# A change to a kernel

A Trainium2 kernel in raw Bass. Each change is traced through the code before it is run; then its result is given, and at the end why.

## The inputs

The reference program's inputs, by name, type and shape:

~~~text
x: float32 [12500, 64]
src: int32 [212500]
dst: int32 [212500]
edge_attr_32: float32 [212500, 32]
edge_type_200: int32 [212500]
L0_gnn_r: float32 [200, 64]
L0_gnn_W: float32 [64, 64]
L1_gnn_W1: float32 [64, 160]
L1_gnn_b1: float32 [64]
L1_gnn_W2: float32 [64, 64]
L1_gnn_b2: float32 [64]
L1_gnn_w_ih: float32 [192, 64]
L1_gnn_w_hh: float32 [192, 64]
L1_gnn_b_ih: float32 [192]
L1_gnn_b_hh: float32 [192]
L2_gnn_W1: float32 [64, 128]
L2_gnn_b1: float32 [128]
L2_gnn_W2: float32 [128, 64]
L2_gnn_b2: float32 [64]
L2_gnn_eps: float32 [1]
L3_gnn_W_l: float32 [64, 64]
L3_gnn_b_l: float32 [64]
L3_gnn_W_r: float32 [64, 64]
~~~

## The kernel

This version passes the check below. Parts that the changes do not touch are left out, as marked.

~~~python
from contextlib import ExitStack
import concourse.bass as bass
from concourse import mybir
ALU = mybir.AluOpType
ACT = mybir.ActivationFunctionType
AX_X = mybir.AxisListType.X
F32 = mybir.dt.float32
BF16 = mybir.dt.bfloat16
I32 = mybir.dt.int32
P = 128
N_NODES = 12500
N_EDGES = 212500
# ... lines 13 to 15 left out
J = 104
# ... lines 17 to 19 left out
GROUPS = J // JG
# ... lines 21 to 23 left out
ST = K * P
SUPERS = -(-N_EDGES // ST)
SUPERS += SUPERS % 2
HALF = SUPERS // 2
# ... lines 28 to 42 left out
PACK = 2 * P
W = 80
ENDS = W + EDGE_F + 1
BASE_MAX = NP - P
EPS = 1e-5
RING = 4
TURNS = SUPERS // RING
LANDED = 16 * K
LAST_TILES = -(-N_EDGES // P) - (SUPERS - 1) * K
WORD = 4
GPS = 8
DSTEP = WORD * GPS
# ... lines 55 to 61 stand in the diff
PIECES = 8
PIECE_ENDS = (0, 12, 24, 36, 48, 60, 72, 85, JU)
HP = 13
RD = 4
UNITS_A = BLOCKS - 1
TURNS_A = 2 * UNITS_A
FIRST_A = TURNS - TURNS_A
TURNS_R = 1
FIRST_STEP = (FIRST_A - TURNS_R) * RING
JQ = 4
assert ENDS <= P and W % 16 == 0 and all((y * (1024 // (W // 16) + 1)) >> 10 == 16 * y // W for y in range(NP // 16))
# ... lines 73 to 79 stand in the diff
    if not (isinstance(value, int) and value <= 0):
        eng.wait_ge(sem, value)
# ... lines 82 to 92 left out
def gnn_kernel(nc, x_in, src_steps, src_rows, dst_rows, src_cols, dst_cols, edge_t, w0bd, w1ab, w1c, w2x, wihx, whx,
               w21, b21, w22, b22, eps_in, wl3, wr3b, out):
    with ExitStack() as ctx:
        def sb(c, name, shape, dt=F32):
            return c.enter_context(nc.sbuf_tensor(name, shape, dt))
        def psum(c, name, shape, dt=F32):
            return c.enter_context(nc.psum_tensor(name, shape, dt))
        def lasting_sem(name):
            return ctx.enter_context(nc.semaphore(name))
        stage_sems = []
        def sem(name):
            stage_sems.append(nc.alloc_semaphore(name=name))
            return stage_sems[-1]
# ... lines 106 to 109 left out
        u_tab = nc.dram_tensor("u_tab", [NP, F], F32).ap()
        dinv_tab = nc.dram_tensor("dinv_tab", [J, P], F32).ap()
        a_tab = nc.dram_tensor("a_tab", [NP, F], F32).ap()
        b_tab = nc.dram_tensor("b_tab", [NP, F], F32).ap()
        h2_tab = nc.dram_tensor("h2_tab", [NP, F], F32).ap()
        h3_tab = nc.dram_tensor("h3_tab", [NP, F], F32).ap()
        sorted_tab = nc.dram_tensor("sorted_tab", [SORTED_ROWS, ROW], F32).ap()
# ... lines 117 to 123 stand in the diff
            return tab[0:NP, :].rearrange("(j p) f -> p j f", p=P)
        x_nm = sb(ctx, "x_nm", [P, J, F])
# ... lines 126 to 135 left out
        ident = sb(ctx, "ident", [P, P])
# ... lines 137 to 154 left out
        def hold(eng, semaphore, value):
            if not (isinstance(value, int) and value <= 0):
                eng.wait_ge(semaphore, value)
                eng.sem_inc(passed, 1)
# ... lines 159 to 167 left out
        class Norm:
# ... lines 169 to 178 left out
            def center(self, dve, c):
                st, cc = self.st, self.chunks[c]
                width = cc.stop - cc.start
# ... lines 182 to 185 left out
            def variance(self, dve, c):
                st, cc = self.st, self.chunks[c]
                dve.wait_ge(squared, self.chunks_before + c + 1)
                width = cc.stop - cc.start
                self.small(dve, dve.tensor_reduce(st[:, 2, cc], self.sq[:, c % 2, 0:width, :], AX_X, ALU.add))
                dve.tensor_scalar(st[:, 3, cc], st[:, 2, cc], 1.0 / F, EPS, ALU.mult, ALU.add).then_inc(var_ready, 1)
            def rescale(self, dve, c):
                st, cc = self.st, self.chunks[c]
                width = cc.stop - cc.start
                dve.wait_ge(rooted, self.chunks_before + c + 1)
                self.small(dve, dve.reciprocal(st[:, 1, cc], st[:, 4, cc]))
                dve.scalar_tensor_tensor(out=h_nm[:, cc, :], in0=h_nm[:, cc, :], scalar=0.0,
                                         in1=st[:, 1, cc, None].to_broadcast([P, width, F]), op0=ALU.max,
                                         op1=ALU.mult).then_inc(normed, 1)
            def square(self, act, c):
                cc = self.chunks[c]
# ... lines 202 to 206 left out
            def root(self, act, c):
                cc = self.chunks[c]
                act.wait_ge(var_ready, self.chunks_before + c + 1)
                nc.scalar.activation(self.st[:, 4, cc], self.st[:, 3, cc], ACT.Sqrt).then_inc(rooted, 1)
            def store(self, sp, table):
                for c, cc in enumerate(self.chunks):
                    sp.wait_ge(normed, self.chunks_before + c + 1)
                    sp.dma_start(by_node(table)[:, cc, :], h_nm[:, cc, :]).then_inc(table_stored, 16)
# ... lines 215 to 220 left out
        with ExitStack() as ph:
# ... lines 222 to 226 left out
            ends = (32, 64, 92, J)
# ... lines 228 to 237 left out
            one_lo = sb(ph, "one_lo", [P, 2, K, P, 2], BF16)
# ... lines 239 to 281 left out
            with nc.Block() as block:
                @block.sync
                def _(sp):
# ... lines 285 to 295 left out
                    for c, end in enumerate(ends):
                        cc = slice(ends[c - 1] if c else 0, end)
# ... lines 298 to 368 left out
                def _(dve):
                    n = 0
                    def step(ins):
                        nonlocal n
                        n += 1
                        ins.then_inc(prep, 1)
# ... lines 375 to 451 left out
                    for c in range(2):
                        half = slice(c * HALF, (c + 1) * HALF)
# ... lines 454 to 547 left out
        with ExitStack() as ph:
# ... lines 549 to 558 left out
            one_lo = sb(ph, "one_lo0", [P, 2, K, P], BF16)
# ... lines 560 to 582 left out
            with nc.Block() as block:
                @block.sync
                def _(sp):
# ... lines 586 to 589 left out
                    def load_windows(r, s):
                        base, more = window_parts_of(s, sp)
# ... lines 592 to 596 left out
                    for i in first_loop_last(sp, TURNS):
                        for r in range(RING):
# ... lines 599 to 602 left out
                            base, more = window_parts_of(s, sp)
# ... lines 604 to 809 left out
                def _(pool):
                    for i in first_loop_last(pool, TURNS):
                        for r in range(RING):
                            s = RING * i + r
                            hold(pool, msg_copied, 2 * s + 2)
                            for k in range(tiles_of(s)):
                                if k % (K // 2) == 0:
                                    hold(pool, at_ready, 2 * s + k // (K // 2) + 1)
                                pool.indirect_dma_start(
                                    sorted_tab[:, :], bass.IndirectOffsetOnAxis(ap=row_at[:, r, k:k + 1], axis=0),
                                    msg[:, r, k, :], None).then_inc(sent[r], 16)
                    for r in range(RING):
                        pool.wait_ge(sent[r], LANDED * TURNS - 16 * (K - LAST_TILES) * (r == RING - 1))
        end_stage()
        early.close()
        with ExitStack() as ph:
# ... lines 826 to 841 left out
            ps_iota = psum(ph, "ps_iota0", [P, 4, P])
# ... lines 843 to 854 left out
            with nc.Block() as block:
                @block.sync
                def _(sp):
                    first_rows = sorted_tab.rearrange("(a s r) f -> a s (r f)", a=1, r=SPAN_ROWS)
                    sp.dma_start(heads[:, 0:SPANS, None], first_rows[:, :, F:ROW], allow_slow_non_contiguous=True).then_inc(heads_in, 16)
                    for i in first_then_loop(sp, SPAN_TURNS):
                        for r in range(RING):
                            s = RING * i + r
                            hold(sp, paired, s - RING + 1)
                            hold(sp, hot_ready[r % 2], 2 * i + r // 2 - 1)
                            hold(sp, sums_past, s - RING + 1)
                            sp.dma_start(landed_rows[:, r, :, :, :].rearrange("p g n f -> p (g n f)"),
                                         sorted_tab[bass.ds(s * SPAN_ROWS, SPAN_ROWS), :]
                                         .rearrange("(p n) f -> p (n f)", p=P)).then_inc(landed[r], 16)
                @block.gpsimd
                def _(pool):
                    for i in first_then_loop(pool, SPAN_TURNS):
                        for r in range(RING):
                            s = RING * i + r
                            b = r % 2
                            hold(pool, seg_main, s - 1)
                            hold(pool, seg_past, s - 1)
                            hold(pool, paired, s + 1)
                            pool.tensor_tensor(shares_of[:, b, :, :], pairs[:, b, :, 0, :], pairs[:, b, :, 1, :],
                                               ALU.add).then_inc(grouped, 1)
                @block.vector
                def _(dve):
# ... lines 882 to 885 left out
                    def accumulate(r, s):
                        b = r % 2
                        base, more = span_parts(s, dve)
# ... lines 889 to 908 left out
                        dve.sem_inc(sums_past, 1)
                    dve.tensor_copy(ps_iota[:, 0, :], iotab[:, :]).then_inc(iota_set, 1)
                    dve.memset(one_row[:, :], 1.0).then_inc(one_set, 1)
                    dve.memset(heads[:, SPANS:SPANS + 1], float(PAD_NODE)).then_inc(tail_set, 1)
# ... lines 913 to 916 left out
                    dve.tensor_tensor(more_r[:, 0, :], heads[:, 1:SPANS + 1], heads[:, 0:SPANS],
                                      ALU.subtract).then_inc(meta_step, 1)
# ... lines 919 to 923 left out
                    dve.scalar_tensor_tensor(out=span_meta[:, :], in0=heads[:, 0:SPANS], scalar=float(PACK2),
                                             in1=head_rows[:, 0, :], op0=ALU.mult, op1=ALU.add).then_inc(meta_step, 1)
# ... lines 926 to 928 left out
                    dve.tensor_tensor(more_r[:, 0, :], head_rows[:, 1, :], head_rows[:, 0, :],
                                      ALU.subtract).then_inc(meta_step, 1)
# ... lines 931 to 971 left out
                def _(pe):
# ... lines 973 to 977 left out
                    def further_products(b, s):
                        base, more = span_parts(s, pe)
# ... lines 980 to 985 left out
                        pe.sem_inc(seg_past, 1)
# ... lines 987 to 1005 left out
        meta_far = sb(ctx, "meta_far", [1, SUPERS], I32)
        cumx_far = sb(ctx, "cumx_far", [1, SUPERS], I32)
# ... lines 1008 to 1021 stand in the diff
            step_n = sb(ph, "step_n", [P, 3, TC])
            step_i = sb(ph, "step_i", [P, TC], I32)
            near = sb(ph, "near", [P, RING, ST], I32)
            near_below = sb(ph, "near_below", [P, 2, ST], BF16)
            start_f = sb(ph, "start_f", [P, TC])
            counts = sb(ph, "counts", [P, THRESHOLDS])
            ends = sb(ph, "plan_ends", [P, 2])
# ... lines 1029 to 1044 stand in the diff
                def _(sp):
                    sp.dma_start(dst_i, dst_rows.rearrange("(c p) e -> p c e", c=2)).then_inc(edges_in, 16)
                    sp.dma_start(src_i, src_rows.rearrange("c p e -> p c e")).then_inc(edges_in, 16)
                    sp.wait_ge(rec_ready, 1)
# ... lines 1049 to 1059 stand in the diff
                              channel_multiplier=WORD * THRESHOLDS).then_inc(limits, 1)
                    pool.wait_ge(near_at, 1)
                    for c in range(TC):
                        if c >= RING:
                            pool.wait_ge(near_counted, c - RING + 1)
# ... lines 1065 to 1072 stand in the diff
                                         stop=True)
                    last.then_inc(ends_turned, 1)
                    pe.wait_ge(flag_ready, 1)
                    pe.matmul(ps_flag[:, 0:2], ones[:, :], flags[:, 4:6], start=True, stop=True).then_inc(flag_spread, 1)
                @block.vector
                def _(dve):
                    n = 0
                    def step(ins):
                        nonlocal n
                        n += 1
                        ins.then_inc(plan, 1)
# ... lines 1084 to 1111 left out
                    dve.sem_inc(rec_ready, 1)
                    for c in range(TC):
                        dve.wait_ge(near_in[c % RING], 16 * (c // RING + 1))
                        dve.tensor_scalar(near_below[:, c % 2, :], near[:, c % RING, :], limit[:, c:c + 1], None,
                                          ALU.is_lt).then_inc(near_counted, 1)
                        dve.wait_ge(near_counted, c + 1)
                        step(dve.tensor_reduce(step_n[:, 2, c:c + 1], near_below[:, c % 2, :], AX_X, ALU.add))
                    settled()
# ... lines 1120 to 1135 stand in the diff
                    settled()
                    for c in range(2):
                        step(dve.tensor_tensor(flags[:, 4 + c:5 + c], flags[:, 1:2], flags[:, 2:3], ALU.mult))
                    settled()
                    dve.sem_inc(flag_ready, 1)
                    step(dve.tensor_scalar(turns_r[:, :], flags[:, 4:6], float(TURNS_R - FIRST_A), float(FIRST_A), ALU.mult,
                                           ALU.add))
                    dve.wait_ge(flag_spread, 1)
# ... lines 1144 to 1163 left out
                    step(dve.scalar_tensor_tensor(out=meta_far[:, :], in0=base_far[0:1, :], scalar=float(PACK),
                                                  in1=rows[:, 2, :], op0=ALU.mult, op1=ALU.add))
                    A, S = FIRST_A * RING, SUPERS
                    step(dve.tensor_tensor_scan(rows[:, 3, A:S], rows[:, 2, A:S], rows[:, 2, A:S], 0.0, ALU.add,
                                                ALU.bypass))
                    settled()
                    step(dve.tensor_tensor_scan(rows[:, 3, 0:A], rows[:, 2, 0:A], rows[:, 2, 0:A], rows[:, 3, S - 1:S],
# ... lines 1171 to 1178 stand in the diff
            LAG = 13
            ends = (7, 15, 22, GROUPS)
            norm = Norm(ph, 1, smalls_before=0 * CHUNKS, bounds=[0] + [e * JG for e in ends])
# ... lines 1182 to 1184 left out
            ps_out = psum(ph, "ps_out", [P, AB, 8, F])
            ps_ht = psum(ph, "ps_ht", [P, AB, 4, P])
# ... lines 1187 to 1193 left out
            with nc.Block() as block:
                @block.sync
                def _(sp):
                    load_first_indices(sp, 1, 0)
                    for g in range(GROUPS):
                        sp.wait_ge(ab_copied, g + 1)
                        for end, tab in enumerate((a_tab, b_tab)):
                            rows_of = tab[g * GN:(g + 1) * GN, :].rearrange("(j p) f -> p j f", p=P)
                            sp.dma_start(rows_of, ab[:, g % 3, end, :, :]).then_inc(ab_out[g % 3], 16)
                    for b in range(3):
                        sp.wait_ge(ab_out[b], 32 * len(range(b, GROUPS, 3)))
                @block.gpsimd
                def _(pool):
                    for g in range(GROUPS):
                        cols = slice(g * JG, (g + 1) * JG)
                        pool.wait_ge(upd_ready, g + 1)
                        pool.tensor_tensor(x_nm[:, cols, :], x_nm[:, cols, :], upd[:, g % 3, :, :],
                                           ALU.add).then_inc(x_updated, 1)
                @block.vector
                def _(dve):
                    for g in range(GROUPS):
# ... lines 1215 to 1217 left out
                        dve.tensor_tensor(upd[:, g % 3, :, :], ps_out[:, g % AB, 0:JG, :],
                                          dinv[:, g * JG:(g + 1) * JG, None].to_broadcast([P, JG, F]),
                                          ALU.mult).then_inc(upd_ready, 1)
# ... lines 1221 to 1267 left out
                def _(act):
                    def keep_h(g):
# ... lines 1270 to 1272 left out
                        nc.scalar.activation(h_t[:, g % AB, :, :], ps_ht[:, g % AB, 0:2, :],
                                             ACT.Copy).then_inc(turned_copied, 1)
                    def keep_ends(g):
# ... lines 1276 to 1278 left out
                        nc.scalar.activation(ab[:, g % 3, :, :, :].rearrange("p e (q c) f -> p q e (c f)", c=2),
                                             ps_ab[:, g % AB, :, :].rearrange("p q (e m) -> p q e m", e=2),
                                             ACT.Copy).then_inc(ab_copied, 1)
# ... lines 1282 to 1295 left out
        def gather_rows(pool, table, dest, landed, used):
            for i in first_loop_last(pool, TURNS):
                for r in range(RING):
# ... lines 1299 to 1301 left out
                    for k in range(tiles_of(s)):
                        pool.indirect_dma_start(
                            dest[:, r, k, :], None, table[:, :],
                            bass.IndirectOffsetOnAxis(ap=idx[:, r, k:k + 1], axis=0)).then_inc(landed[r], 16)
        end_stage()
        with ExitStack() as ph:
# ... lines 1308 to 1315 left out
            hot = sb(ph, "hot1", [P, 2, K, W])
            act_rows = sb(ph, "act_rows", [P, 2, K, F + 1])
# ... lines 1318 to 1329 stand in the diff
            ps_seg = psum(ph, "ps_seg1", [P, 4, P])
            ps_iota = psum(ph, "ps_iota1", [P, 4, P])
# ... lines 1332 to 1340 stand in the diff
            relx_ready, dstx_spread, hotx_ready, prex_done, segx_hot, segx_done = (
                sem(f"l1_{n}") for n in ("relx_ready", "dstx_spread", "hotx_ready", "prex_done", "segx_hot", "segx_done"))
            pre_main, pre_done, pre_added, act_ready, seg_main, acc_done = (
                sem(f"l1_{n}") for n in ("pre_main", "pre_done", "pre_added", "act_ready", "seg_main", "acc_done"))
            with nc.Block() as block:
                @block.sync
                def _(sp):
                    for i in first_then_loop(sp, TURNS):
                        for r in range(RING):
                            s = RING * i + r
                            base, more = window_parts_of(s, sp)
                            if not isinstance(i, int):
                                hold(sp, landed[r], LANDED * i)
                                sp.dma_start(idx[:, r, :], src_steps[bass.ds(s, 1), :, :].rearrange("s p k -> p (s k)")
                                             ).then_inc(idx_in[1][r], 16)
# ... lines 1356 to 1366 stand in the diff
                                    hold(sp, pre_main, s + 1)
                                    hold(sp, prex_done, seen + w + 1)
                                    sp.dma_start(ends_w[0:W, r, :],
                                                 b_tab[bass.ds(further(sp, base, w), W), :]).then_inc(win_x, 16)
                                    hold(sp, win_x, (seen + w + 1) * 16)
# ... lines 1372 to 1379 stand in the diff
                    def one_hots(b, offsets):
# ... lines 1381 to 1393 stand in the diff
                    def relate(b, s):
                        need(dve, dst_spread, s - 1)
                        need(dve, hot_ready, s - 1)
                        dve.tensor_scalar(rel[:, b, :], dstf[:, bass.ds(s * K, K)], base_all[:, bass.ds(s, 1)], -1.0,
                                          ALU.subtract, ALU.max).then_inc(rel_f, 1)
                        dve.wait_ge(rel_f, s + 1)
                        dve.tensor_scalar(relb[:, b, :], rel[:, b, :], float(P), None, ALU.min).then_inc(rel_ready, 1)
                    def accumulate(b, s, base):
                        cols = acc_t[0:F + 1, bass.ds(base, W)]
# ... lines 1403 to 1422 stand in the diff
                        with dve.If(more > 0):
# ... lines 1424 to 1427 left out
                            with dve.Fori(0, more) as w:
                                hold(dve, segx_done, seen + w + 1)
                                dve.tensor_scalar(relx[:, :], relx[:, :], -float(W), None, ALU.add)
# ... lines 1431 to 1437 left out
                    for i in first_loop_last(dve, TURNS):
                        for r in range(RING):
# ... lines 1440 to 1444 left out
                            dve.tensor_scalar(ends_of[0:W, r, :, :], ps_dst[0:W, :, :], pidx[0:W, 0:1], None,
                                              ALU.is_equal).then_inc(hot_t_ready, 1)
# ... lines 1447 to 1454 stand in the diff
                                if not (isinstance(s, int) and s == 0):
                                    further_sums(1 - b, s - 1)
                                own_more = dve.value_load(meta[0:1, bass.ds(s, 1)], min_val=0,
                                                          max_val=BASE_MAX * PACK + PACK - 1) % PACK
                                with dve.If(own_more > 0):
# ... lines 1460 to 1462 left out
                                    with dve.Fori(0, own_more) as w:
# ... lines 1464 to 1466 left out
                                        dve.tensor_scalar(relxb[:, :], relx[:, :], -1.0, float(P), ALU.max,
# ... lines 1468 to 1471 left out
                                        dve.tensor_scalar(ends_of[0:W, r, :, :], ps_dst[0:W, :, :], pidx[0:W, 0:1], None,
                                                          ALU.is_equal).then_inc(hotx_ready, 1)
# ... lines 1474 to 1480 stand in the diff
                            dve.tensor_tensor(pre[:, b, :, :], ps_pre[:, b, :, :], a_rows[:, r, :, :],
                                              ALU.add).then_inc(pre_added, 1)
                    base, more = window_parts_of(SUPERS - 1, dve)
                    accumulate(1, SUPERS - 1, base)
                    further_sums(1, SUPERS - 1)
                @block.tensor
                def _(pe):
# ... lines 1488 to 1502 left out
                    def further_sums(b, s):
                        base, more = window_parts_of(s, pe)
# ... lines 1505 to 1512 left out
                    def groups(b, s, low, high):
                        for k in range(low, high):
# ... lines 1515 to 1519 left out
                            pe.matmul(ps_adj[:, k % 2, 0:KEYS], one_lo[:, b, k, :], one_key[:, b, k, :], start=True,
                                      stop=True).then_inc(adj_done, 1)
                    pe.wait_ge(edge_w_in, 16 * RING)
                    for started in (dstx_spread, prex_done, segx_done):
                        pe.sem_inc(started, 1)
# ... lines 1525 to 1574 left out
                def _(act):
# ... lines 1576 to 1578 left out
                    def keep(b, s, stored, low, high):
                        for k in range(low, high):
# ... lines 1581 to 1583 left out
                            nc.scalar.activation(adj[:, b, :, k * WORD:(k + 1) * WORD],
                                                 ps_adj[:, k % 2, 0:KEYS].rearrange("p (j d) -> p j d", d=WORD),
                                                 ACT.Copy).then_inc(adj_kept, 1)
# ... lines 1587 to 1611 left out
        with ExitStack() as ph:
            GBUF = 3
            HBUF = 2
            ends = (8, 16, 23, GROUPS)
# ... lines 1616 to 1632 left out
                def _(sp):
                    load_first_indices(sp, 2, FIRST_A * RING)
                    sp.dma_start(cnt_tab.rearrange("(a j) p -> a (j p)", a=1), acc_t[F:F + 1, :]).then_inc(cnt_out, 16)
                    sp.wait_ge(cnt_out, 16)
                    sp.dma_start(cnt_j[:, :], cnt_tab).then_inc(cnt_back, 16)
                    sp.wait_ge(cnt_back, 16)
                    norm.store(sp, h2_tab)
# ... lines 1640 to 1703 left out
                def _(pool):
                    for g in range(GROUPS):
                        cols = slice(g * JG, (g + 1) * JG)
                        b = g % GBUF
                        pool.wait_ge(n_ready, g + 1)
                        if g >= GBUF:
                            pool.wait_ge(x_done, g - GBUF + 1)
                        pool.tensor_tensor(mix[:, b, :, :], h_nm[:, cols, :], new[:, b, :, :], ALU.subtract).then_inc(d1, 1)
                        pool.wait_ge(d1, g + 1)
                        pool.tensor_tensor(mix[:, b, :, :], mix[:, b, :, :], rz[:, b, :, F:2 * F], ALU.mult).then_inc(d2, 1)
                        pool.wait_ge(d2, g + 1)
                        pool.tensor_tensor(mix[:, b, :, :], mix[:, b, :, :], new[:, b, :, :], ALU.add).then_inc(d3, 1)
# ... lines 1716 to 1753 left out
        def edge_sums(layer, table):
            with ExitStack() as ph:
# ... lines 1756 to 1765 left out
                ps_iota = psum(ph, f"ps_iota{layer}", [P, 4, P])
# ... lines 1767 to 1806 left out
                with nc.Block() as block:
                    @block.sync
                    def _(sp):
                        sp.dma_start(by_node(x_tab), x_nm[:, :, :]).then_inc(x_saved, 16)
                        def load_indices(r, t, s):
                            hold(sp, landed[r], LANDED * t)
                            sp.dma_start(idx[:, r, :], src_steps[bass.ds(s, 1), :, :].rearrange("s p k -> p (s k)")
                                         ).then_inc(idx_in[layer][r], 16)
                        with sp.Fori(1, TURNS_A) as i:
                            for r in range(RING):
                                load_indices(r, i, FIRST_A * RING + RING * i + r)
                        for i, steps in rest(sp):
                            for r in range(RING):
                                load_indices(r, TURNS_A + i, steps[r])
# ... lines 1821 to 1837 left out
                    def _(dve):
# ... lines 1839 to 1862 left out
                        def accumulate(q, s, b):
                            base, more = far_parts(s, dve)
# ... lines 1865 to 1981 left out
                    def _(pe):
# ... lines 1983 to 2011 left out
                        def products(q, s, r, t, b):
                            word = pe.value_load(meta_far[0:1, bass.ds(s, 1)], min_val=0,
                                                 max_val=BASE_MAX * PACK + PACK - 1)
# ... lines 2015 to 2054 left out
        with ExitStack() as ph:
            HB = 3
            ends = (8, 16, 23, GROUPS)
# ... lines 2058 to 2084 left out
                def _(act):
                    for g in range(GROUPS):
                        act.wait_ge(hid_done, g + 1)
                        if g >= HB:
                            act.wait_ge(out_ready, g - HB + 1)
                        nc.scalar.activation(hid[:, g % HB, :], ps_hid[:, g % HB, :], ACT.Relu,
                                             bias=b21_sb[:, 0:1]).then_inc(hid_ready, 1)
                        for c, end in enumerate(ends[:-1]):
                            if g == end + 2:
                                norm.square(act, c)
                            if g == end + 4:
                                norm.root(act, c)
                    norm.square(act, CHUNKS - 1)
                    norm.root(act, CHUNKS - 2)
                    norm.root(act, CHUNKS - 1)
# ... lines 2100 to 2120 left out
                def _(sp):
                    load_first_indices(sp, 3, FIRST_A * RING)
                    norm.store(sp, h3_tab)
# ... lines 2124 to 2126 left out
        with ExitStack() as ph:
            GB = 8
            NG = J // GB
            LIN = 3
            ends = (4, 8, 11, NG)
# ... lines 2132 to 2135 left out
            with nc.Block() as block:
                @block.tensor
                def _(pe):
                    for g in range(NG):
                        if g >= 4:
                            pe.wait_ge(meaned, g - 3)
                        for q in range(GB):
                            j = g * GB + q
                            last = pe.matmul(ps_l[:, g % 4, q, :], acc_t[:, j * P:(j + 1) * P], wl3_sb[:, :],
                                             start=True, stop=True)
                        last.then_inc(l_done, 1)
# ... lines 2147 to 2164 left out
                def _(pool):
                    for g in range(NG):
                        cols = slice(g * GB, (g + 1) * GB)
                        pool.wait_ge(meaned, g + 1)
                        pool.tensor_tensor(lin[:, g % LIN, :, :], lin[:, g % LIN, :, :], h_nm[:, cols, :],
                                           ALU.add).then_inc(summed, 1)
                @block.sync
                def _(sp):
                    first = 0
                    for end in ends:
                        cc = slice(first * GB, end * GB)
                        sp.wait_ge(x_done, end)
                        sp.dma_start(by_node(out)[:, cc, :], x_nm[:, cc, :]).then_inc(stored, 16)
                        first = end
                    sp.wait_ge(stored, 16 * len(ends))
# ... lines 2180 to 2246 left out
~~~

## The check

Each version is built for the chip and then run in the instruction-level simulator with its race detector on. The run must end, and the outputs must be finite and agree with the reference within bounds. A version can fail by a data race, a semaphore race, a deadlock, NaN or inf, wrong values, a read of memory that it has not written, or a refusal by the build. The simulator fills memory that was never written with NaN and refuses most reads of bytes that still belong to an earlier tile. The race detector takes semaphore waits and drains, with what follows from them, as order. Queue order serves between TensorE's matmuls and transposes, except in the row-tile case below; on another engine it does not order a compute instruction's write after an earlier compute instruction's read, whatever the distance. It also counts as data races, when nothing orders them, two engines on one PSUM bank and 32-partition quadrant, reads included; two matmuls from different row tiles of one tiling mode into one bank and quadrant; and two Pool instructions in which different Q7 cores both read or both write the same 16 partitions, the cores being counted from each operand's start partition. A wait on an engine's compute instruction covers its earlier compute instructions. Most reads of SBUF or PSUM bytes last written under another tensor's name are refused, padding included.

## Change 1, to the kernel above

~~~diff
--- before.py
+++ after.py
@@ -55,7 +55,11 @@
 KEYS = JU * WORD
 CODE = 512
 DENSE = SUPERS * DSTEP
-THRESHOLDS = DENSE // WORD // P
+NODE_GROUPS = DENSE // WORD
+THRESHOLDS = -(-NODE_GROUPS // P)
+BATCH = 4
+BATCHES = -(-THRESHOLDS // BATCH)
+END_ROW, END_COL = divmod(NODE_GROUPS, THRESHOLDS) if NODE_GROUPS < P * THRESHOLDS else (P - 1, THRESHOLDS)
 DCOLS = 512
 DCHUNKS = DCOLS // DSTEP
 BLOCKS = DENSE // DCOLS
@@ -73,7 +77,7 @@
 assert SORTED_ROWS % (FILLS * P) == 0 and FILL_ROWS * ROW <= NP - 3 * ST and SUPERS * F == NP and SORTED_ROWS < 1 << 24
 assert SPAN_GROUPS * SPANS * SHARE >= EP + (SHARE - 1) * JU * P and JU * P <= NP
 assert SUPERS % RING == 0 and SPANS % RING == 0 and 0 < LAST_TILES <= K
-assert KEYS <= CODE and THRESHOLDS * P * WORD == DENSE and BLOCKS * DCOLS == DENSE and FIRST_A * RING <= P
+assert KEYS <= CODE and END_ROW < P and BLOCKS * DCOLS == DENSE and GPS % 2 == 0 and FIRST_A * RING <= P
 assert 2 * PIECES == 4 * RING and TURNS_A * JQ < JU <= (TURNS_A + 1) * JQ and (TURNS_A + 1) * JQ <= J
 assert GROUPS % 2 == 0 and J % CHUNKS == 0 and PAD_NODE + P <= NP <= PACK * W and HALF <= P
 def need(eng, sem, value):
@@ -117,7 +121,6 @@
         lo_tab = nc.dram_tensor("lo_tab", [SUPERS + 1, ST], BF16).ap()
         cnt_tab = nc.dram_tensor("cnt_tab", [J, P], F32).ap()
         rec_tab = nc.dram_tensor("rec_tab", [EP, 2], F32).ap()
-        starts_tab = nc.dram_tensor("starts_tab", [P, THRESHOLDS], F32).ap()
         x_tab = nc.dram_tensor("x_tab", [NP, F], F32).ap()
         adj_tab = nc.dram_tensor("adj_tab", [SUPERS, P, JU * DSTEP], BF16).ap()
         def by_node(tab):
@@ -1008,14 +1011,17 @@
         is_dense = sb(ctx, "is_dense", [P, 2])
         turns_r = sb(ctx, "turns_r", [1, 2], I32)
         until_dense = ExitStack()
-        starts = sb(until_dense, "starts", [1, P * THRESHOLDS], I32)
+        key_all = sb(until_dense, "key_all", [P, P, THRESHOLDS])
+        lo_all = sb(until_dense, "lo_all", [P, P, THRESHOLDS], BF16)
         with ExitStack() as ph:
             TC = THRESHOLDS + 1
             edges = h_nm[0:HALF, :, :].rearrange("p j f -> p (j f)").bitcast(I32)
             src_i, dst_i, part_i = (edges[:, n * 2 * ST:(n + 1) * 2 * ST].rearrange("p (c e) -> p c e", c=2)
                                     for n in range(3))
             low_i = sb(ph, "low_i", [HALF, 2, ST], I32)
-            rec = sb(ph, "rec_rows", [HALF, 2, ST, 2])
+            rec_run = sb(ph, "rec_run", [P, max(4 * ST, THRESHOLDS * 2 * P)])
+            rec = rec_run[0:HALF, 0:4 * ST].rearrange("p (c e a) -> p c e a", c=2, a=2)
+            run = rec_run[:, 0:THRESHOLDS * 2 * P].rearrange("p (c e a) -> p c e a", e=P, a=2)
             limit_i = sb(ph, "limit_i", [P, TC], I32)
             limit = sb(ph, "limit", [P, TC])
             below = sb(ph, "below", [P, TC, SUPERS])
@@ -1029,16 +1035,21 @@
             flags = sb(ph, "flags", [1, 8])
             ones = sb(ph, "plan_ones", [1, P])
             first_dense = sb(ph, "first_dense", [P, 2])
-            start_row = sb(ph, "start_row", [1, P * THRESHOLDS])
+            start_i = sb(ph, "start_i", [P, THRESHOLDS], I32)
+            run_part = sb(ph, "run_part", [P, 2, 2, BATCH, P])
             rows = sb(ph, "plan_rows", [1, 8, SUPERS])
-            rows_int = sb(ph, "plan_rows_int", [1, 6, SUPERS], I32)
+            rows_int = below[0:1, 0:6, :].bitcast(I32)
             ps_ends = psum(ph, "ps_ends", [P, 512])
             ps_flag = psum(ph, "ps_flag", [P, 512])
+            ps_run = psum(ph, "ps_run", [P, 2, 2, BATCH, P])
             edges_in, rec_ready, rec_out, limits, near_at, near_counted, plan = (
                 sem(f"p_{n}") for n in ("edges_in", "rec_ready", "rec_out", "limits", "near_at", "near_counted", "plan"))
-            starts_ready, starts_out, starts_in, ends_ready, ends_turned, flag_ready, flag_spread = (
-                sem(f"p_{n}") for n in ("starts_ready", "starts_out", "starts_in", "ends_ready", "ends_turned",
-                                        "flag_ready", "flag_spread"))
+            starts_ready, ends_ready, ends_turned, flag_ready, flag_spread = (
+                sem(f"p_{n}") for n in ("starts_ready", "ends_ready", "ends_turned", "flag_ready", "flag_spread"))
+            keys_split, lo_split, run_turned, keys_kept, lo_kept = (
+                sem(f"p_{n}") for n in ("keys_split", "lo_split", "run_turned", "keys_kept", "lo_kept"))
+            run_in = [sem(f"p_run_in{n}") for n in range(BATCHES)]
+            batches = [slice(n * BATCH, min(n * BATCH + BATCH, THRESHOLDS)) for n in range(BATCHES)]
             near_in = [sem(f"p_near_in{b}") for b in range(RING)]
             with nc.Block() as block:
                 @block.sync
@@ -1049,11 +1060,6 @@
                     by_row = rec_tab.rearrange("(c p e) a -> c p (e a)", c=2, p=HALF)
                     for c in range(2):
                         sp.dma_start(by_row[c], rec[:, c, :, :].rearrange("p e a -> p (e a)")).then_inc(rec_out, 16)
-                    sp.wait_ge(starts_ready, 1)
-                    sp.dma_start(starts_tab, start_f[:, 0:THRESHOLDS]).then_inc(starts_out, 16)
-                    sp.wait_ge(starts_out, 16)
-                    sp.dma_start(start_row[:, :], starts_tab.rearrange("(a p) t -> a (p t)", a=1)).then_inc(starts_in, 16)
-                    sp.wait_ge(rec_out, 32)
                 @block.gpsimd
                 def _(pool):
                     pool.iota(limit_i[:, :], [[WORD, TC]], base=0,
@@ -1065,8 +1071,43 @@
                         pool.indirect_dma_start(near[:, c % RING, :], None, dst_rows[:, :],
                                                 bass.IndirectOffsetOnAxis(ap=step_i[:, c:c + 1], axis=0)
                                                 ).then_inc(near_in[c % RING], 16)
+                    pool.wait_ge(rec_out, 32)
+                    pool.wait_ge(starts_ready, 1)
+                    for c in range(THRESHOLDS):
+                        pool.indirect_dma_start(run[:, c, :, :].rearrange("p e a -> p (e a)"), None, rec_tab[:, :],
+                                                bass.IndirectOffsetOnAxis(ap=start_i[:, c:c + 1], axis=0)
+                                                ).then_inc(run_in[c // BATCH], 16)
+                @block.scalar
+                def _(act):
+                    for n, cc in enumerate(batches):
+                        width = cc.stop - cc.start
+                        act.wait_ge(run_in[n], 16 * width)
+                        if n >= 2:
+                            act.wait_ge(run_turned, n - 1)
+                        nc.scalar.activation(run_part[:, n % 2, 1, 0:width, :], run[:, cc, :, 1], ACT.Copy).then_inc(lo_split, 1)
+                        if n >= 1:
+                            cc = batches[n - 1]
+                            act.wait_ge(run_turned, n)
+                            nc.scalar.activation(lo_all[:, :, cc].rearrange("e p c -> e c p"),
+                                                 ps_run[:, (n - 1) % 2, 1, 0:cc.stop - cc.start, :],
+                                                 ACT.Copy).then_inc(lo_kept, 1)
+                    cc = batches[-1]
+                    act.wait_ge(run_turned, BATCHES)
+                    nc.scalar.activation(lo_all[:, :, cc].rearrange("e p c -> e c p"),
+                                         ps_run[:, (BATCHES - 1) % 2, 1, 0:cc.stop - cc.start, :],
+                                         ACT.Copy).then_inc(lo_kept, 1)
                 @block.tensor
                 def _(pe):
+                    for n, cc in enumerate(batches):
+                        pe.wait_ge(keys_split, n + 1)
+                        pe.wait_ge(lo_split, n + 1)
+                        if n >= 2:
+                            pe.wait_ge(keys_kept, n - 1)
+                            pe.wait_ge(lo_kept, n - 1)
+                        for a in range(2):
+                            for c in range(cc.stop - cc.start):
+                                last = pe.transpose(ps_run[:, n % 2, a, c, :], run_part[:, n % 2, a, c, :], ident[:, :])
+                        last.then_inc(run_turned, 1)
                     pe.wait_ge(ends_ready, 1)
                     for c in range(2):
                         last = pe.matmul(ps_ends[0:1, c * P:(c + 1) * P], ends[:, c:c + 1], ident[:, :], start=True,
@@ -1120,16 +1161,33 @@
                     step(dve.scalar_tensor_tensor(out=start_f[:, :], in0=step_n[:, 1, :], scalar=float(ST),
                                                   in1=step_n[:, 2, :], op0=ALU.mult, op1=ALU.add))
                     settled()
-                    dve.sem_inc(starts_ready, 1)
+                    dve.tensor_copy(start_i[:, :], start_f[:, 0:THRESHOLDS]).then_inc(starts_ready, 1)
                     step(dve.tensor_tensor(counts[:, :], start_f[:, 1:TC], start_f[:, 0:THRESHOLDS], ALU.subtract))
-                    step(dve.tensor_copy(ends[:, 1:2], start_f[:, THRESHOLDS:TC]))
+                    step(dve.tensor_copy(ends[:, 1:2], start_f[:, END_COL:END_COL + 1]))
                     settled()
                     step(dve.tensor_reduce(ends[:, 0:1], counts[:, :], AX_X, ALU.max))
                     settled()
                     dve.sem_inc(ends_ready, 1)
+                    def keep_keys(n):
+                        cc = batches[n]
+                        dve.wait_ge(run_turned, n + 1)
+                        dve.tensor_copy(key_all[:, :, cc].rearrange("e p c -> e c p"),
+                                        ps_run[:, n % 2, 0, 0:cc.stop - cc.start, :]).then_inc(keys_kept, 1)
+                    for m, cc in enumerate(batches):
+                        width = cc.stop - cc.start
+                        dve.wait_ge(run_in[m], 16 * width)
+                        if m >= 2:
+                            dve.wait_ge(run_turned, m - 1)
+                        dve.scalar_tensor_tensor(out=run_part[:, m % 2, 0, 0:width, :],
+                                                 in0=limit[:, cc, None].to_broadcast([P, width, P]),
+                                                 scalar=-float(CODE // WORD), in1=run[:, cc, :, 0], op0=ALU.mult,
+                                                 op1=ALU.add).then_inc(keys_split, 1)
+                        if m >= 1:
+                            keep_keys(m - 1)
+                    keep_keys(BATCHES - 1)
                     dve.wait_ge(ends_turned, 1)
                     step(dve.tensor_reduce(flags[:, 0:1], ps_ends[0:1, 0:P], AX_X, ALU.max))
-                    step(dve.tensor_scalar(flags[:, 2:3], ps_ends[0:1, 2 * P - 1:2 * P], float(FIRST_STEP * ST), None,
+                    step(dve.tensor_scalar(flags[:, 2:3], ps_ends[0:1, P + END_ROW:P + END_ROW + 1], float(FIRST_STEP * ST), None,
                                            ALU.is_ge))
                     settled()
                     step(dve.tensor_scalar(flags[:, 1:2], flags[:, 0:1], float(P), None, ALU.is_le))
@@ -1171,8 +1229,6 @@
                                                 ALU.add, ALU.bypass))
                     settled()
                     step(dve.tensor_tensor(cumx_far[:, :], rows[:, 3, :], rows[:, 2, :], ALU.subtract))
-                    dve.wait_ge(starts_in, 16)
-                    step(dve.tensor_copy(starts[:, :], start_row[:, :]))
         end_stage()
         with ExitStack() as ph:
             AB = 2
@@ -1318,12 +1374,8 @@
             ps_dst = psum(ph, "ps_dst1", [P, K, P])
             ps_pre = psum(ph, "ps_pre", [P, 2, K, F])
             keys_i = sb(ph, "keys_i", [P, KEYS], I32)
-            steps_i = sb(ph, "steps_i", [P, SUPERS], I32)
-            group_i = sb(ph, "group_i", [P, GPS], I32)
-            step_code = sb(ph, "step_code", [P, SUPERS])
-            group_code = sb(ph, "group_code", [P, GPS])
-            rec = sb(ph, "rec", [P, RING, GPS, 2])
-            key_of = sb(ph, "key_of", [P, 2, GPS])
+            keys = key_all[:, :, :].rearrange("e p c -> e (p c)")
+            lows = lo_all[:, :, :].rearrange("e p c -> e (p c)")
             one_lo = sb(ph, "one_lo1", [P, 2, GPS, P], BF16)
             one_key = sb(ph, "one_key", [P, 2, GPS, KEYS], BF16)
             adj = sb(ph, "adj", [P, 2, JU, DSTEP], BF16)
@@ -1332,9 +1384,9 @@
             ps_adj = psum(ph, "ps_adj", [P, 2, 4 * P])
             win_in, edge_in, landed = ([sem(f"l1_{n}{r}") for r in range(RING)] for n in ("win_in", "edge_in", "landed"))
             edge_w_in = sem("l1_edge_w_in")
-            rec_in, adj_out = [sem(f"l1_rec_in{r}") for r in range(RING)], [sem(f"l1_adj_out{b}") for b in range(2)]
-            counters, codes_set, keyed, lo_hot, key_hot, adj_done, adj_kept = (
-                sem(f"l1_{n}") for n in ("counters", "codes_set", "keyed", "lo_hot", "key_hot", "adj_done", "adj_kept"))
+            adj_out = [sem(f"l1_adj_out{b}") for b in range(2)]
+            counters, lo_hot, key_hot, adj_done, adj_kept = (
+                sem(f"l1_{n}") for n in ("counters", "lo_hot", "key_hot", "adj_done", "adj_kept"))
             iota_set, cleared, ones_ready, win_x, rel_f, rel_ready, dst_spread, hot_t_ready, hot_ready = (
                 sem(f"l1_{n}") for n in ("iota_set", "cleared", "ones_ready", "win_x", "rel_f", "rel_ready", "dst_spread",
                                          "hot_t_ready", "hot_ready"))
@@ -1356,11 +1408,6 @@
                             hold(sp, pre_done, s - RING + 1)
                             sp.dma_start(ends_of[W:ENDS, r, :, :].rearrange("p k e -> p (k e)"), edge_t[:, bass.ds(s * ST, ST)]).then_inc(edge_in[r], 16)
                             sp.dma_start(ends_w[0:W, r, :], b_tab[bass.ds(base, W), :]).then_inc(win_in[r], 16)
-                            hold(sp, lo_hot, s - RING + 1)
-                            hold(sp, keyed, s - RING + 1)
-                            for k in range(GPS):
-                                at = sp.value_load(starts[0:1, bass.ds(s * GPS + k, 1)], min_val=0, max_val=N_EDGES)
-                                sp.dma_start(rec[:, r, k, :], rec_tab[bass.ds(at, P), :]).then_inc(rec_in[r], 16)
                             with sp.If(more > 0):
                                 seen = before(sp, s)
                                 with sp.Fori(0, more) as w:
@@ -1372,8 +1419,6 @@
                 @block.gpsimd
                 def _(pool):
                     pool.iota(keys_i[:, :], [[1, KEYS]], base=0, channel_multiplier=0).then_inc(counters, 1)
-                    pool.iota(steps_i[:, :], [[CODE * GPS, SUPERS]], base=0, channel_multiplier=0).then_inc(counters, 1)
-                    pool.iota(group_i[:, :], [[CODE, GPS]], base=0, channel_multiplier=0).then_inc(counters, 1)
                     gather_rows(pool, a_tab, a_rows, landed, pre_added)
                 @block.vector
                 def _(dve):
@@ -1381,13 +1426,10 @@
                         return dve.tensor_tensor(hot[:, b, :, :], ps_iota[:, 0:1, 0:W].to_broadcast([P, K, W]),
                                                  offsets[:, :, None].to_broadcast([P, K, W]), ALU.is_equal)
                     key_row = ps_iota[:, :, :].rearrange("p a b -> p (a b)")[:, None, 0:KEYS]
-                    dve.wait_ge(counters, 3)
+                    dve.wait_ge(counters, 1)
                     dve.tensor_copy(key_row[:, 0, :], keys_i[:, :]).then_inc(iota_set, 1)
-                    dve.tensor_copy(step_code[:, :], steps_i[:, :]).then_inc(codes_set, 1)
-                    dve.tensor_copy(group_code[:, :], group_i[:, :]).then_inc(codes_set, 1)
                     dve.memset(acc_t[0:F, :], 0.0).then_inc(cleared, 1)
                     dve.memset(acc_t[F:F + 2, :], 1.0).then_inc(cleared, 1)
-                    dve.wait_ge(codes_set, 2)
                     dve.memset(act_rows[:, :, :, :], 1.0).then_inc(ones_ready, 1)
                     dve.wait_ge(iota_set, 1)
                     dve.wait_ge(cleared, 2)
@@ -1403,20 +1445,16 @@
                         need(dve, acc_done, s)
                         dve.wait_ge(seg_main, s + 1)
                         dve.tensor_tensor(cols, cols, ps_seg[0:F + 1, 0, 0:W], ALU.add).then_inc(acc_done, 1)
-                    def group_keys(i, r):
-                        s, b = RING * i + r, r % 2
-                        dve.wait_ge(rec_in[r], 16 * GPS * i + 16 * GPS)
+                    def group_rows(s, r):
                         hold(dve, adj_done, GPS * (s - 1))
-                        dve.scalar_tensor_tensor(out=key_of[:, b, :], in0=rec[:, r, :, 0],
-                                                 scalar=step_code[:, bass.ds(s, 1)], in1=group_code[:, :],
-                                                 op0=ALU.subtract, op1=ALU.subtract).then_inc(keyed, 1)
-                        dve.tensor_tensor(one_lo[:, b, :, :], ps_iota[:, 0:1, :].to_broadcast([P, GPS, P]),
-                                          rec[:, r, :, 1:2].to_broadcast([P, GPS, P]), ALU.is_equal).then_inc(lo_hot, 1)
-                        dve.wait_ge(keyed, s + 1)
-                    def group_columns(i, r, h):
-                        b, half = r % 2, slice(h * (GPS // 2), (h + 1) * (GPS // 2))
-                        dve.tensor_tensor(one_key[:, b, half, :], key_row.to_broadcast([P, GPS // 2, KEYS]),
-                                          key_of[:, b, half, None].to_broadcast([P, GPS // 2, KEYS]),
+                        dve.tensor_tensor(one_lo[:, r % 2, :, :], ps_iota[:, 0:1, :].to_broadcast([P, GPS, P]),
+                                          lows[:, bass.ds(s * GPS, GPS), None].to_broadcast([P, GPS, P]),
+                                          ALU.is_equal).then_inc(lo_hot, 1)
+                    def group_columns(s, r, h):
+                        half = GPS // 2
+                        dve.tensor_tensor(one_key[:, r % 2, h * half:h * half + half, :],
+                                          key_row.to_broadcast([P, half, KEYS]),
+                                          keys[:, bass.ds(s * GPS + h * half, half), None].to_broadcast([P, half, KEYS]),
                                           ALU.is_equal).then_inc(key_hot, 1)
                     def further_sums(b, s):
                         base, more = window_parts_of(s, dve)
@@ -1447,8 +1485,8 @@
                             need(dve, pre_done, s)
                             dve.wait_ge(rel_f, s + 1)
                             one_hots(b, rel[:, b, :]).then_inc(hot_ready, 1)
-                            group_keys(i, r)
-                            group_columns(i, r, 0)
+                            group_rows(s, r)
+                            group_columns(s, r, 0)
                             if not (isinstance(s, int) and s == 0):
                                 accumulate(1 - b, s - 1, last_base)
                             with dve.If(more > 0):
@@ -1474,7 +1512,7 @@
                                         dve.drain()
                                 dve.drain()
                             relate(1 - b, s + 1)
-                            group_columns(i, r, 1)
+                            group_columns(s, r, 1)
                             need(dve, act_ready, s - 1)
                             hold(dve, pre_done, s + 1)
                             dve.wait_ge(landed[r], LANDED * i + 16 * tiles_of(s))
~~~

### Trace

1. The diff, hunk by hunk.
   - Constants: `THRESHOLDS` becomes a ceiling; `BATCH`, `BATCHES`, `END_ROW`, `END_COL` are new, and one assert is reworded.
   - DRAM: `starts_tab` goes.
   - Lasting SBUF: `starts` is replaced by `key_all` (F32) and `lo_all` (BF16).
   - Plan stage SBUF: `rec` and `run` share `rec_run`; `start_i` and `run_part` are new; `rows_int` becomes a view of `below`; `start_row` goes.
   - Plan stage PSUM and semaphores: `ps_run` and ten or so semaphores are added, the starts DMA semaphores go.
   - SP loses the starts round trip and its wait on `rec_out`. Pool gains 13 gathers, ACT a block, PE transposes, DVE the split and keep loops.
   - Layer 1: the `rec` loads, `keyed`, `codes_set` and two iotas go; `group_rows` and `group_columns` read `lows` and `keys`.

2. Sizes. J = 104 gives NP = 13312. With K = 8, ST = 1024 and SUPERS = 208, `SUPERS * F == NP` holds for F = 64. DENSE = 208·32 = 6656 and NODE_GROUPS = 1664. THRESHOLDS = 13, and 13·128 = 1664 exactly, so END_ROW, END_COL = (127, 13) by the else arm. BATCHES = 4 with widths 4, 4, 4, 1. `start_f[:, END_COL:END_COL + 1]` is column 13 of TC = 14, the old `THRESHOLDS:TC`; `P + END_ROW` = 255 is the old `2 * P - 1`. No value changes there.

3. PSUM. `ps_run` is 2·2·4·128·4 = 8192 bytes, four banks; `ps_ends` and `ps_flag` take one each. Layer 1's printed tensors already sum to eight banks (1 + 1 + 2 + 2 + 2), so nothing lasting sits beside the six. Each (buffer, a) pair is one 2 KiB bank.

4. SBUF. Lasting: 6656 + 3328 replaces 6656, so +3328 bytes per partition. Plan stage: `rec_run` is max(4096, 3328) floats, as large as the old `rec`; `run_part` adds 8192 and `start_i` 52, while `start_row` (6656) and `rows_int` (4992) go. The plan stage ends about level. Layer 1 drops about 2048, so it grows by about 1.3 KB. The total rests on omitted lines; growth is small.

5. Could a gather overwrite `rec` while it is still being stored? DVE fills it, SP waits `rec_ready`, two DMAs raise `rec_out` to 32, and `pool.wait_ge(rec_out, 32)` precedes all 13 gathers. The full count means all data landed, so the bytes of `rec` have been read and `rec_tab` is written. `start_i` is written after `settled()` and raises `starts_ready`, which Pool also awaits. Removing SP's own wait therefore leaves no orphan.

6. Bounds and contents of the gather. Each index is a row of `rec_tab` (two floats), and the destination takes 256 floats per partition: 128 consecutive rows. The start is at most 212500, so the end is 212628. The `by_row` store covers 2·104·1024 = 212992 rows, all written. The destination is wider than the table's row; another printed gather, into `near`, takes ST elements per partition. Whether the builder accepts a run longer than a source row is not shown, and the Trainium skill does not say. The access is contiguous and in range.

7. Gather completion. `run_in[c // BATCH]` gets 4, 4, 4 and 1 DMAs; the waits are `16 * width`, hence 64, 64, 64, 16. Each wait asks for the total that its semaphore ever receives, so no partial count from two DMAs in flight can satisfy it.

8. The pipeline by hand. DVE: split 0; split 1; keep 0 awaits `run_turned` 1; split 2 awaits 1; keep 1 awaits 2; split 3 awaits 2; keep 2 awaits 3; keep 3 awaits 4. ACT runs the same pattern for a = 1. PE batch 0 awaits `keys_split` 1 and `lo_split` 1; batch 2 also awaits `keys_kept` 1 and `lo_kept` 1; batch 3 awaits 2 of each. Every wait is on an earlier batch or on the same one, where split comes before turn and turn before keep, and split m, behind which keep m − 1 stands, awaits no later turn than that of batch m − 2, so there is no cycle. PE does `ends_ready` after all four, and DVE waits `ends_turned` only after keep 3. That closes the deadlock question.

9. Races in it. Slot m % 2 of `run_part` is rewritten after `run_turned` ≥ m − 1, when batches through m − 2 have been read. PE rewrites `ps_run` slot n % 2 once both readers have kept batch n − 2. `last` is the final transpose of a = 1, and waiting on it covers the a = 0 ones. While DVE reads bank (n, 0) and ACT bank (n, 1), PE can only be in the other slot. The PSUM rule of the Trainium skill, two engines apart by bank or quadrant, is met.

10. Values. `limit` holds 4·group, and −128 times it, now added, is −512·group, the negative of the removed `step_code` plus `group_code`, which were subtracted. The product stays below 2^20, exact in fp32. The transpose gives [e, p]; `key_all[:, :, cc]` seen as e c p stores group p·13 + c at flat p·13 + c, the order `starts` had. All 128 partitions of `run_part` are written for the widths transposed, so no NaN enters the products. `lo_all` as BF16 holds an index compared with 0..127, exact in that format.

11. Does `for m` disturb `step`'s counter `n`? The loop variable is `m`, and `keep_keys(n)` shadows it only as a parameter, so `plan` counts stay right.

12. `rows_int` on `below`: a view of the same tensor, 14·208 words against 6·208 needed. Its writes and the reads of `below` are partly left out; several printed `settled()` calls, such as the one after the `near` loop, precede the late rows arithmetic.

13. Layer 1, waits lost. `dve.wait_ge(keyed, s + 1)` also covered earlier DVE work, so each neighbour is tested. `rel` is rewritten after `need(dve, hot_ready, s - 1)`, which covers both `relb` and the one-hots that read it. `acc_t` has `need(dve, acc_done, s)`, `pre` has `need(dve, act_ready, s - 1)`. `one_lo` and `one_key` keep `hold(dve, adj_done, GPS * (s - 1))`: at s = 2 it awaits 8, all products of step 0; at s = 207 it awaits 1648. Nothing printed leaned on `keyed` alone.

14. Layer 1, counts and operands. `lo_hot` still rises once a step, `key_hot` twice. `counters` now receives one increment and is awaited at 1. The setup keeps `iota_set` 1 and `cleared` 2. At s = 207, `lows` reads columns 1656..1663, the last. Each comparison has one PSUM input and one SBUF input, legal for VectorE, and starts at partition 0. SP loses only the holds that guarded the removed `rec` ring.

15. `key_all` and `lo_all` are written in the plan stage and read two blocks later. The old `starts` copy, the last of its stage, was handed over the same way across `end_stage()`; the body of `end_stage` is among the lines left out.

16. Weighing. No race, cycle or wrong index follows from the printed lines. The riskiest new access is the gather into `run` over the old `rec` bytes, closed by `pool.wait_ge(rec_out, 32)`; what stays open is the builder's view of a run wider than a row, and the unprinted SBUF total. The forecast is a pass.

Verdict before the run: it passes the check (chance of passing: 77 in 100).

### Result

The version passed the check. It also gave the right result on a Trainium2 chip.

## Why change 1 passed

A near version failed with a data race:

~~~text
RaceCondition: Single-core race (core 0)
READ(flags) without proper synchronization with prior op WRITE(flags) which is DVE instruction #4596, but this READ is only synchronized with DVE instructions through #4593.
Prior Instruction I-8709 : DVE TensorReduce wait:S[p_ends_turned]>=1 out=[dt.float32@flags_set:[[8, 1], [1, 1]]] in=[dt.float32@ps_ends_set:[[512, 1], [1, 128]]] op=AluOpType.max axis=AxisListType.X  update:S[p_plan]++1
[cut]
~~~

From that version to this one:

~~~diff
--- before.py
+++ after.py
@@ -1174,15 +1174,15 @@
                         dve.tensor_copy(key_all[:, :, cc].rearrange("e p c -> e c p"),
                                         ps_run[:, n % 2, 0, 0:cc.stop - cc.start, :]).then_inc(keys_kept, 1)
-                    for n, cc in enumerate(batches):
+                    for m, cc in enumerate(batches):
                         width = cc.stop - cc.start
-                        dve.wait_ge(run_in[n], 16 * width)
-                        if n >= 2:
-                            dve.wait_ge(run_turned, n - 1)
-                        dve.scalar_tensor_tensor(out=run_part[:, n % 2, 0, 0:width, :],
+                        dve.wait_ge(run_in[m], 16 * width)
+                        if m >= 2:
+                            dve.wait_ge(run_turned, m - 1)
+                        dve.scalar_tensor_tensor(out=run_part[:, m % 2, 0, 0:width, :],
                                                  in0=limit[:, cc, None].to_broadcast([P, width, P]),
                                                  scalar=-float(CODE // WORD), in1=run[:, cc, :, 0], op0=ALU.mult,
                                                  op1=ALU.add).then_inc(keys_split, 1)
-                        if n >= 1:
-                            keep_keys(n - 1)
+                        if m >= 1:
+                            keep_keys(m - 1)
                     keep_keys(BATCHES - 1)
                     dve.wait_ge(ends_turned, 1)
~~~

The easiest place to break was the name of a loop variable. In the DVE block `step` does `nonlocal n`, `n += 1` and `ins.then_inc(plan, 1)`, so `n` is the running target for `plan`; the body of `settled` is left out, but it very likely waits on `plan` for `n`. The passing version loops with `for m, cc in enumerate(batches)`, and in `keep_keys(n)` the name is only a parameter, so the count survives.

The near version wrote `for n, cc in enumerate(batches)` in the same function. With four batches it left `n` at 3. The next two `step` calls made it 5, a value `plan` had long passed, since the loop over `TC` alone had made 14 steps. The following `settled()` then held nothing.

The message names I-8709, the `TensorReduce` into `flags` behind `p_ends_turned`. The unordered reader is likely `dve.tensor_scalar(flags[:, 1:2], flags[:, 0:1], ...)`. The rule comes from the message. The Trainium skill's VectorE page says that the DRAIN does not make a same-engine read-after-write safe, but its stale reads were measured between two consecutive ops, and one intervening DVE op removed them; here the `tensor_scalar` into `flags[:, 2:3]` stands between. The near version on a chip: not run.

The trace in hindsight. Step 11 decided it: it asked whether the new loop disturbs `step`'s counter and closed that with the variable `m`, exactly the line by which the near version differs. The batch widths, semaphore totals, bank counts and byte differences recount as stated.

The result settles the two doubts left open: the build accepted a gather run wider than a `rec_tab` row, and SBUF had room. Step 11 relied on the left-out body of `settled`, step 12 partly on unprinted accesses to `below`, and step 2 on K = 8, which no printed line gives.

To carry over. When a loop is added to a function whose helper counts semaphore increments through `nonlocal`, check that no loop variable reuses the counter's name, because a lowered count makes later waits pass at once.
